# A change to a kernel

A Trainium2 kernel in Tile for eight cores. Each change is traced through the code before it is run; then its result is given, and at the end why.

## The inputs

From the reference program:

~~~python
kernel_name = 'mk_macaron_d1_jaxref_r8_2fffa6'
~~~

The reference program's inputs, by name, type and shape, before any split over the cores:

~~~text
L0_attn_hidden_states: bfloat16 [8, 256, 512]
L0_attn_Wq: bfloat16 [4096, 512]
L0_attn_Wk: bfloat16 [1024, 512]
L0_attn_Wv: bfloat16 [1024, 512]
L0_attn_Wo: bfloat16 [512, 4096]
L0_ffn_router_w: bfloat16 [512, 16]
L0_ffn_router_b: bfloat16 [16]
L0_ffn_router_bias: bfloat16 [16]
L0_ffn_ew1: bfloat16 [16, 512, 128]
L0_ffn_eb1: bfloat16 [16, 128]
L0_ffn_ew2: bfloat16 [16, 512, 128]
L0_ffn_eb2: bfloat16 [16, 128]
L0_ffn_ew3: bfloat16 [16, 128, 512]
L0_ffn_eb3: bfloat16 [16, 512]
L0_ffn_sw1: bfloat16 [512, 256]
L0_ffn_sb1: bfloat16 [256]
L0_ffn_sw2: bfloat16 [512, 256]
L0_ffn_sb2: bfloat16 [256]
L0_ffn_sw3: bfloat16 [256, 512]
L0_ffn_sb3: bfloat16 [512]
~~~

## The kernel

This version passes the check below.

~~~python
import numpy as np
import ml_dtypes
import concourse.tile as tile
import concourse.bass as bass
from concourse import mybir
BF = mybir.dt.bfloat16
F32 = mybir.dt.float32
U32 = mybir.dt.uint32
I32 = mybir.dt.int32
ACTF = mybir.ActivationFunctionType
ALU = mybir.AluOpType
AX = mybir.AxisListType
ET = mybir.EngineType
S, E, H, KV, D = 256, 512, 32, 8, 128
NE, INTER, SI = 16, 128, 256
WARM0 = 40
NS = 5
SCALE = 1.0 / float(np.sqrt(D))
NEG = -1e30
WHY = "an index that max_index found in a row of 16"
WHYN = "a count of 16 flags"
def input_shard_spec():
    return {"L0_attn_hidden_states": (("core_a", "core_b", "hbm"), None, None)}
def kernel(tc, ins, outs):
    nc = tc.nc
    out = outs[0]
    x_in = ins["L0_attn_hidden_states"]
    def I(k):
        h = ins["L0_ffn_" + k]
        return h[tuple(slice(None) for _ in h.shape)]
    Wq, Wk, Wv, Wo = (ins["L0_attn_W" + c] for c in "qkvo")
    inv = 1.0 / (10000.0 ** (np.arange(0, D, 2, dtype=np.float32) / D))
    ang = np.arange(S, dtype=np.float32)[None, :] * inv[:, None]
    ang = np.concatenate([ang, ang], 0)
    sgn = np.concatenate([np.ones((64, 1)), -np.ones((64, 1))], 0)
    tabs = np.stack([np.cos(ang), np.sin(ang) * sgn], 1).astype(ml_dtypes.bfloat16)
    tabs_d = nc.inline_tensor(tabs, name="rope_tabs")
    ii = np.arange(128)
    mA = np.where(ii[None, :] >= ii[:, None], 0.0, NEG)
    mB = np.where(ii[None, :] <= ii[:, None], 0.0, NEG)
    eye = np.eye(128)
    io = np.concatenate([np.tile(np.arange(16)[None], (128, 1)), np.arange(128)[:, None], np.full((128, 1), -0.5)], 1)
    cst = np.concatenate([eye, np.ones((128, 16)), 2 * eye, io], 1).astype(ml_dtypes.bfloat16)
    cst_d = nc.inline_tensor(cst, name="cst_tab")
    msk = np.concatenate([np.tile(mA, 4), np.tile(mB, 4)], 1).astype(ml_dtypes.bfloat16)
    msk_d = nc.inline_tensor(msk, name="msk_tab")
    with (
        tc.sbuf_pool(name="w", bufs=1) as W,
        tc.sbuf_pool(name="a", bufs=1) as A,
        tc.sbuf_pool(name="t", bufs=2) as T,
        tc.psum_pool(name="ps", bufs=4) as PS,
        tc.psum_pool(name="tp", bufs=2) as PT,
        tc.psum_pool(name="acc", bufs=2) as PA,
    ):
        x = [A.tile([128, E], BF, name=f"x{t}") for t in range(2)]
        for t in range(2):
            nc.sync.dma_start(x[t][:], x_in[0, t * 128:(t + 1) * 128, :])
        cs = W.tile([128, 290], BF, name="cs")
        nc.scalar.dma_start(cs[:], cst_d[:])
        ident, ones, ident2 = cs[:, 0:128], cs[:, 128:144], cs[:, 144:272]
        rw = W.tile([128, 4, NE], BF, name="rw")
        nc.scalar.dma_start(rw[:], I("router_w").rearrange("(p c) e -> p c e", c=4))
        rbb = W.tile([128, 2, NE], BF, name="rbb")
        nc.scalar.dma_start(rbb[:, 0, :], I("router_b")[None, :].broadcast_to([128, NE]))
        nc.scalar.dma_start(rbb[:, 1, :], I("router_bias")[None, :].broadcast_to([128, NE]))
        iot = W.tile([128, 18], F32, name="iot")
        nc.vector.tensor_copy(iot[:], cs[:, 272:290])
        iota, iotap, mhalf = iot[:, 0:16], iot[0:16, 16:17], iot[:, 17:18]
        sb = W.tile([2, 2, 128], BF, name="sb")
        nc.gpsimd.dma_start(sb[:, 0, :], I("sb1").rearrange("(a b) -> a b", b=128))
        nc.gpsimd.dma_start(sb[:, 1, :], I("sb2").rearrange("(a b) -> a b", b=128))
        sw1 = W.tile([128, 4, SI], BF, name="sw1")
        sw2 = W.tile([128, 4, SI], BF, name="sw2")
        sw3 = W.tile([128, 2, E], BF, name="sw3")
        nc.sync.dma_start(sw1[:], I("sw1").rearrange("(p c) i -> p c i", c=4))
        nc.sync.dma_start(sw2[:], I("sw2").rearrange("(p c) i -> p c i", c=4))
        nc.sync.dma_start(sw3[:], I("sw3").rearrange("(k p) e -> p k e", p=128))
        eb = W.tile([16, 2, 128], BF, name="eb")
        nc.scalar.dma_start(eb[:, 0, :], I("eb1"))
        nc.scalar.dma_start(eb[:, 1, :], I("eb2"))
        b3 = W.tile([17, E], BF, name="b3")
        nc.scalar.dma_start(b3[0:16, :], I("eb3"))
        nc.scalar.dma_start(b3[16:17, :], I("sb3")[None, :])
        b3x2 = W.tile([17, E], BF, name="b3x2")
        msk_t = W.tile([128, 1024], BF, name="msk")
        mask = [msk_t[:, 0:512], msk_t[:, 512:1024]]
        tabs_t = W.tile([128, 2, S], BF, name="tabs")
        big = W.tile([128, 3, NE, E], BF, name="big")
        bigf = big[:].rearrange("p a b c -> p (a b c)")
        WvT = bigf[:, 0:4096].rearrange("p (c n) -> p c n", c=4)
        WkT = bigf[:, 4096:8192].rearrange("p (c n) -> p c n", c=4)
        WqT = [bigf[:, 8192 + 2048 * g:8192 + 2048 * (g + 1)].rearrange("p (c n) -> p c n", c=4) for g in range(KV)]
        WoT = W.tile([128, KV, 4, E], BF, name="WoT")
        nc.sync.dma_start_transpose(WvT, Wv[:, :])
        nc.sync.dma_start_transpose(WkT, Wk[:, :])
        nc.sync.dma_start_transpose(WqT[0], Wq[0:512, :])
        def load_attn_weights():
            for g in range(1, KV + 4):
                if g < KV:
                    nc.sync.dma_start_transpose(WqT[g], Wq[g * 512:(g + 1) * 512, :])
                if g == 1:
                    nc.scalar.dma_start(tabs_t[:], tabs_d[:])
                    nc.scalar.dma_start(msk_t[:], msk_d[:])
                if g >= 4:
                    nc.sync.dma_start_transpose(WoT[:, g - 4], Wo[:, (g - 4) * 512:(g - 3) * 512])
        def psum(shape, dt, name):
            return PS.tile(shape, dt, name=name, tag="ps")
        zero = W.tile([128, 128], BF, name="zero")
        nc.vector.memset(zero[:], 0.0)
        def warm(n):
            wp = psum([128, 128], F32, "warm")
            for _ in range(n):
                nc.tensor.matmul(wp[:], lhsT=zero[:], rhs=zero[:], start=True, stop=True)
        warm(WARM0)
        sb_ps = psum([128, 4], F32, "sb_ps")
        for j in range(2):
            nc.tensor.matmul(sb_ps[:, 2 * j:2 * j + 2], lhsT=sb[:, j, :], rhs=ident[0:2, 0:2], start=True, stop=True)
        sbT = W.tile([128, 4], F32, name="sbT")
        nc.vector.tensor_copy(sbT[:], sb_ps[:])
        sbh = W.tile([128, 2], F32, name="sbh")
        nc.vector.tensor_scalar(sbh[:], sb_ps[:, 0:2], 0.5, None, ALU.mult)
        def layernorm_steps(src, strided, dst, eps=1e-5):
            st = T.tile([128, 6], F32, name="st")
            nc.vector.bn_stats(st[:], src)
            mv = T.tile([128, 2], F32, name="mv")
            nc.vector.bn_aggr(mv[:], st[:])
            ve = T.tile([128, 1], F32, name="ve")
            nc.vector.tensor_scalar(ve[:], mv[:, 1:2], eps, None, ALU.add)
            yield
            rstd = T.tile([128, 1], F32, name="rstd")
            nc.gpsimd.tensor_tensor(rstd[:], ve[:], mhalf, ALU.pow)
            yield
            xn = T.tile([128, E], BF, name="xn")
            nc.vector.tensor_scalar(xn[:], src, mv[:, 0:1], rstd[:], ALU.subtract, ALU.mult)
            yield
            tp = PT.tile([128, 4, 128], BF, name="tpx", tag="tp")
            for c in range(4):
                src_c = xn[:].rearrange("p (q c) -> p c q", c=4)[:, c, :] if strided else xn[:, c * 128:(c + 1) * 128]
                nc.tensor.transpose(tp[:, c, :], src_c, ident)
            yield
            nc.vector.tensor_copy(dst, tp[:])
        class FFN:
            def __init__(self, srcs, tag, resident, steps=False):
                self.steps = self.route(srcs, tag, resident)
                self.hs = [[] for _ in srcs]
                self.acc = [None] * len(srcs)
                if not steps:
                    for _ in self.steps:
                        pass
            def route(self, srcs, tag, resident):
                self.nt, self.tag, self.resident = len(srcs), tag, resident
                self.n = n = 128 * self.nt
                self.xT = A.tile([128, 4, n], BF, name="xT_" + tag)
                self.gT = A.tile([17, n], BF, name="gT_" + tag)
                cn = None
                gates = []
                for t, src in enumerate(srcs):
                    yield from layernorm_steps(src, True, self.xT[:, :, t * 128:(t + 1) * 128])
                    yield
                    lg = psum([128, NE], F32, "lg")
                    for c in range(4):
                        nc.tensor.matmul(lg[:], lhsT=self.xT[:, c, t * 128:(t + 1) * 128], rhs=rw[:, c, :],
                                         start=(c == 0), stop=(c == 3))
                    yield f"logits{t}"
                    l = T.tile([128, NE], F32, name="l")
                    nc.vector.tensor_tensor(l[:], lg[:], rbb[:, 0, :], ALU.add)
                    nm = T.tile([128, 1], F32, name="nm")
                    nc.vector.tensor_reduce(nm[:], l[:], axis=AX.X, op=ALU.max, negate=True)
                    yield
                    ex = T.tile([128, NE], F32, name="ex")
                    sm = T.tile([128, 1], F32, name="sm")
                    nc.scalar.activation(ex[:], l[:], ACTF.Exp, bias=nm[:], accum_out=sm[:])
                    yield
                    rs = T.tile([128, 1], F32, name="rs")
                    nc.vector.reciprocal(rs[:], sm[:])
                    sc = T.tile([128, NE], F32, name="sc")
                    nc.vector.scalar_tensor_tensor(sc[:], ex[:], rs[:], rbb[:, 1, :], ALU.mult, ALU.add)
                    yield
                    m8 = T.tile([128, 8], F32, name="m8")
                    i8 = T.tile([128, 8], U32, name="i8")
                    nc.vector.max_with_indices(m8[:], i8[:], sc[:])
                    yield
                    oh = T.tile([128, 2, NE], BF, name="oh")
                    nc.vector.tensor_tensor(oh[:], iota[:, None, :].broadcast_to([128, 2, NE]),
                                            i8[:, 0:2, None].broadcast_to([128, 2, NE]), ALU.is_equal)
                    nz = T.tile([128, NE], BF, name="nz")
                    nc.vector.tensor_tensor(nz[:], oh[:, 0, :], oh[:, 1, :], ALU.add)
                    gab = T.tile([128, 2, NE], F32, name="gab")
                    nc.vector.tensor_tensor(gab[:], oh[:], m8[:, 0:2, None].broadcast_to([128, 2, NE]), ALU.mult)
                    gate = T.tile([128, 17], BF, name="gate")
                    nc.gpsimd.memset(gate[:, 16:17], 1.0)
                    nc.vector.tensor_tensor(gate[:, 0:16], gab[:, 0, :], gab[:, 1, :], ALU.add)
                    gates.append((gate, nz))
                yield
                cn = psum([16, NE], F32, "cn")
                for t in range(self.nt):
                    nc.tensor.matmul(cn[:], lhsT=ones, rhs=gates[t][1][:], start=(t == 0), stop=(t == self.nt - 1))
                yield "counted"
                key = T.tile([16, NE], F32, name="key")
                nc.vector.scalar_tensor_tensor(key[:], cn[:], 32.0, iota[0:16, :], ALU.mult, ALU.add)
                idx = A.tile([16, 16], U32, name="idx_" + tag)
                k8 = T.tile([16, 8], F32, name="k8")
                nc.vector.max_with_indices(k8[:], idx[:, 0:8], key[:])
                self.idx = idx
                self.regs = {}
                self.P = A.tile([16, 16], BF, name="P_" + tag)
                nc.vector.tensor_scalar(self.P[:, 0:8], idx[:, 0:8], iotap, None, ALU.is_equal)
                yield
                key2 = T.tile([16, NE], F32, name="key2")
                nc.vector.match_replace(key2[:], k8[:], key[:], -1.0)
                k8b = T.tile([16, 8], F32, name="k8b")
                nc.vector.max_with_indices(k8b[:], idx[:, 8:16], key2[:])
                nc.vector.tensor_scalar(self.P[:, 8:16], idx[:, 8:16], iotap, None, ALU.is_equal)
                yield
                self.nf = T.tile([16, NE], F32, name="nf")
                nact = T.tile([16, 1], F32, name="nact")
                nc.vector.tensor_scalar(self.nf[:], key[:], 31.5, 0.0, ALU.is_gt, ALU.add, accum_out=nact[:])
                self.ni = A.tile([16, 1], I32, name="ni_" + tag)
                nc.vector.tensor_copy(self.ni[:], nact[:])
                yield
                for t in range(self.nt):
                    gps = PT.tile([17, 128], BF, name="gps", tag="tp")
                    nc.tensor.transpose(gps[:], gates[t][0][:], ident)
                    yield
                    nc.vector.tensor_copy(self.gT[:, t * 128:(t + 1) * 128], gps[:])
                self.G = A.tile([128, NE, n], BF, name="G_" + tag, tag={"f1": "qT", "f20": "G", "f21": "kT"}[tag])
                bps = psum([128, 2, 16], F32, "bps")
                for j in range(2):
                    nc.tensor.matmul(bps[:, j, :], lhsT=eb[:, j, :], rhs=self.P[:], start=True, stop=True)
                yield
                self.bT = A.tile([128, 2, 16], F32, name="bT_" + tag)
                nc.vector.tensor_copy(self.bT[:], bps[:])
                self.bh = A.tile([128, 16], F32, name="bh_" + tag)
                nc.vector.tensor_scalar(self.bh[:], bps[:, 0, :], 0.5, None, ALU.mult)
                self.w = {}
            def load_regs(self, s0, n):
                _, vals = nc.values_load_multi_w_load_instructions(
                    self.idx[0:1, s0:s0 + n], engines=[ET.PE] if self.resident else [ET.SP], min_val=0,
                    max_val=NE - 1, skip_runtime_bounds_check_because=WHY)
                for j, v in enumerate(vals):
                    self.regs[s0 + j] = v
                    if self.resident:
                        self.w[s0 + j] = [big[:, k, bass.ds(v, 1), :].rearrange("p o i -> p (o i)") for k in range(3)]
            def load(self, s, e=None):
                e = self.regs[s] if e is None else e
                w = W.tile([128, 3, E], BF, name=f"slot{s}_{self.tag}", tag=f"sl{s}")
                for j, nm in enumerate(("ew1", "ew2")):
                    nc.sync.dma_start(w[:, j, :].rearrange("p (c i) -> p c i", c=4),
                                  I(nm)[bass.ds(e, 1)].rearrange("o (p c) i -> p (o c) i", c=4))
                self.last_load = nc.sync.dma_start(w[:, 2, :], I("ew3")[bass.ds(e, 1)].rearrange("o p e -> p (o e)"))
                self.w[s] = [w[:, k, :] for k in range(3)]
            def gates(self, s0, ns):
                n = self.n
                per = 512 // n
                for s in range(s0, s0 + ns, per):
                    per = min(per, s0 + ns - s)
                    gp = psum([128, per, n], F32, "gp")
                    for j in range(per):
                        nc.tensor.matmul(gp[:, j, :], lhsT=self.P[:, s + j:s + j + 1].broadcast_to([16, 128]),
                                         rhs=self.gT[0:16, :], start=True, stop=True)
                    nc.scalar.copy(self.G[:, s:s + per, :], gp[:])
            def hidden(self, ts, w1, w2, bh, b1, b2, w3, g):
                lo, n = ts[0] * 128, 128 * len(ts)
                hp = psum([128, 2, n], F32, "hp")
                for j, w in enumerate((w1, w2)):
                    for c in range(4):
                        nc.tensor.matmul(hp[:, j, :], lhsT=w(c), rhs=self.xT[:, c, lo:lo + n],
                                         start=(c == 0), stop=(c == 3))
                if not self.resident:
                    s1 = T.tile([128, n], BF, name="s1", bufs=2)
                    nc.scalar.activation(s1[:], hp[:, 0, :], ACTF.Silu, bias=b1)
                    return ts, hp, s1, None, b2, w3, g
                th = T.tile([128, n], F32, name="th", bufs=3)
                nc.scalar.activation(th[:], hp[:, 0, :], ACTF.Tanh, bias=bh, scale=0.5)
                za = T.tile([128, n], F32, name="za", bufs=3)
                nc.scalar.activation(za[:], hp[:, 0, :], ACTF.Identity, bias=b1)
                return ts, hp, za, th, b2, w3, g
            def hidden_fin(self, unit):
                ts, hp, ag, th, b2, w3, g = unit
                n = 128 * len(ts)
                if th is not None:
                    zz = T.tile([128, n], F32, name="zz", bufs=2)
                    nc.vector.scalar_tensor_tensor(zz[:], th[:], 1.0, ag[:], ALU.add, ALU.mult)
                    ag = zz
                hh = T.tile([128, n], BF, name="hh", bufs=4)
                nc.vector.scalar_tensor_tensor(hh[:], hp[:, 1, :], b2, ag[:], ALU.add, ALU.mult)
                if g is not None:
                    hg = T.tile([128, n], BF, name="hg", bufs=5)
                    (nc.gpsimd if self.resident else nc.vector).tensor_tensor(hg[:], hh[:], g, ALU.mult)
                    hh = hg
                for j, t in enumerate(ts):
                    self.hs[t].append((hh[:, j * 128:(j + 1) * 128], w3))
            def down(self, t, first=False):
                for k, (hh, w3) in enumerate(self.hs[t]):
                    nc.tensor.matmul(self.acc[t][:], lhsT=hh, rhs=w3, start=first and k == 0, stop=False)
                self.hs[t] = []
            def shared(self, ts, k):
                if k == 0:
                    for t in ts:
                        self.acc[t] = PA.tile([128, E], F32, name="facc", tag="acc")
                return self.hidden(ts, lambda c: sw1[:, c, k * 128:(k + 1) * 128], lambda c: sw2[:, c, k * 128:(k + 1) * 128],
                                   sbh[:, k:k + 1], sbT[:, k:k + 1], sbT[:, 2 + k:3 + k], sw3[:, k, :], None)
            def slot(self, ts, s):
                w = self.w[s]
                return self.hidden(ts, lambda c: w[0][:, c * 128:(c + 1) * 128], lambda c: w[1][:, c * 128:(c + 1) * 128],
                                   self.bh[:, s:s + 1], self.bT[:, 0, s:s + 1], self.bT[:, 1, s:s + 1], w[2],
                                   self.G[:, s, ts[0] * 128:(ts[-1] + 1) * 128])
            def any_slot(self, i):
                Ps = T.tile([16, 1], BF, name="Ps")
                nc.vector.tensor_copy(Ps[:], self.P[:, bass.ds(i, 1)])
                bs = T.tile([128, 3], F32, name="bs")
                for j in range(2):
                    nc.vector.tensor_copy(bs[:, j:j + 1], self.bT[:, j, bass.ds(i, 1)])
                nc.vector.tensor_copy(bs[:, 2:3], self.bh[:, bass.ds(i, 1)])
                ix = T.tile([1, 1], U32, name="ix")
                nc.vector.tensor_copy(ix[:], self.idx[0:1, bass.ds(i, 1)])
                e = nc.values_load(ix[0:1, 0:1], engines=[ET.PE] if self.resident else [ET.SP], min_val=0,
                                   max_val=NE - 1, skip_runtime_bounds_check_because=WHY)
                if self.resident:
                    w = [big[:, k, bass.ds(e, 1), :].rearrange("p o i -> p (o i)") for k in range(3)]
                else:
                    self.load("x", e)
                    w = self.w["x"]
                n = self.n
                gp = psum([128, n], F32, "gp")
                nc.tensor.matmul(gp[:], lhsT=Ps[:].broadcast_to([16, 128]), rhs=self.gT[0:16, :], start=True, stop=True)
                g = T.tile([128, n], BF, name="g1")
                nc.scalar.copy(g[:], gp[:])
                ts = list(range(self.nt))
                self.hidden_fin(self.hidden(
                    ts, lambda c: w[0][:, c * 128:(c + 1) * 128], lambda c: w[1][:, c * 128:(c + 1) * 128],
                    bs[:, 2:3], bs[:, 0:1], bs[:, 1:2], w[2], g[:]))
                for t in ts:
                    self.down(t)
            def bias3(self, t):
                nc.tensor.matmul(self.acc[t][:], lhsT=self.gT[:, t * 128:(t + 1) * 128], rhs=(b3x2 if self.resident else b3)[:],
                                 start=False, stop=True)
        x2 = [A.tile([128, E], BF, name=f"x2_{t}") for t in range(2)]
        def rest(fs, ni):
            n_act = nc.values_load(ni[0:1, 0:1], min_val=0, max_val=NE, skip_runtime_bounds_check_because=WHYN)
            with tc.If(n_act > NS):
                for f in fs:
                    if f.resident:
                        f.load_regs(NS, 2)
                    f.gates(NS, 2)
                    for s in range(NS, NS + 2):
                        f.hidden_fin(f.slot(list(range(f.nt)), s))
                        for t in range(f.nt):
                            f.down(t)
                with tc.If(n_act > NS + 2):
                    with tc.For_i(NS + 2, n_act, 1) as i:
                        for f in fs:
                            f.any_slot(i)
        f1 = FFN([x[0][:], x[1][:]], "f1", False, steps=True)
        with tc.manual_schedule(engines={ET.PE}):
            for mark in f1.steps:
                if mark == "logits1":
                    with tc.high_priority(-300):
                        sh0 = f1.shared([0, 1], 0)
                if mark == "counted":
                    with tc.high_priority(-300):
                        sh1 = f1.shared([0, 1], 1)
                        f1.hidden_fin(sh0)
            f1.hidden_fin(sh1)
            for t in range(2):
                f1.down(t, True)
                nc.tensor.matmul(f1.acc[t][:], lhsT=ident2, rhs=x[t][:], start=False, stop=False)
        nc.scalar.mul(b3x2[:], b3[:], 2.0)
        f1.load_regs(0, NS + 2)
        for s in range(NS + 2):
            f1.load(s)
        with tc.issue_after(f1.last_load.ins):
            load_attn_weights()
        rest([f1], f1.ni)
        f1.gates(0, NS)
        xaT = A.tile([128, 4, S], BF, name="xaT")
        for s in range(NS):
            f1.hidden_fin(f1.slot([0, 1], s))
        for t in range(2):
            f1.down(t)
            f1.bias3(t)
        for t in range(2):
            for _ in layernorm_steps(f1.acc[t][:], False, xaT[:, :, t * 128:(t + 1) * 128], 4e-5):
                pass
            nc.scalar.activation(x2[t][:], f1.acc[t][:], ACTF.Copy, scale=0.5)
        v = A.tile([128, 2, KV * D], BF, name="v")
        for t in range(2):
            for n in range(2):
                pv = psum([128, 512], F32, "pv")
                for c in range(4):
                    nc.tensor.matmul(pv[:], lhsT=xaT[:, c, t * 128:(t + 1) * 128], rhs=WvT[:, c, n * 512:(n + 1) * 512],
                                     start=(c == 0), stop=(c == 3))
                nc.scalar.copy(v[:, t, n * 512:(n + 1) * 512], pv[:])
        cosb = tabs_t[:, 0:1, :].broadcast_to([128, 2, S])
        sinb = tabs_t[:, 1:2, :].broadcast_to([128, 2, S])
        def proj_rope(w, dst, scale, split=1, add_eng=nc.gpsimd):
            pq = psum([128, 2, S], F32, "pq")
            n = S if split == 1 else 128
            for t in range(split):
                for j in range(2):
                    for c in range(4):
                        nc.tensor.matmul(pq[:, j, t * n:(t + 1) * n], lhsT=w[:, c, j * 128:(j + 1) * 128],
                                         rhs=xaT[:, c, t * n:(t + 1) * n], start=(c == 0), stop=(c == 3))
            raw = T.tile([128, 2, S], BF, name="raw", bufs=5)
            nc.scalar.activation(raw[:], pq[:], ACTF.Copy, scale=scale)
            yield
            qc = T.tile([128, 2, S], BF, name="qc", bufs=3)
            nc.vector.tensor_tensor(qc[:], raw[:], cosb, ALU.mult)
            qs = T.tile([128, 2, S], BF, name="qs", bufs=3)
            nc.vector.tensor_tensor(qs[0:64], raw[64:128], sinb[64:128], ALU.mult)
            nc.vector.tensor_tensor(qs[64:128], raw[0:64], sinb[0:64], ALU.mult)
            add_eng.tensor_tensor(dst, qc[:], qs[:], ALU.add)
        kT = A.tile([128, KV, S], BF, name="kT")
        qT = A.tile([128, H, S], BF, name="qT")
        oacc = {}
        x3 = [A.tile([128, E], F32, name=f"x3_{t}") for t in range(2)]
        def k_proj(j, **kw):
            return proj_rope(WkT[:, :, j * 256:(j + 1) * 256], kT[:, 2 * j:2 * j + 2, :], 1.0, 2, **kw)
        def q_proj(g, j, **kw):
            return proj_rope(WqT[g][:, :, j * 256:(j + 1) * 256], qT[:, g * 4 + 2 * j:g * 4 + 2 * j + 2, :], SCALE, **kw)
        def all_of(*gens):
            for gen in gens:
                for _ in gen:
                    pass
        seq = [(g, 0) for g in range(KV)] + [(g, 1) for g in range(KV)]
        N = len(seq)
        sps, nms, prs, pns, pts, ats = {}, {}, {}, {}, {}, {}
        def scores(i):
            g, b = seq[i]
            qs_, ks_ = b * 128, (1 - b) * 128
            sps[i] = sp = psum([128, 4, 128], F32, "sp")
            nc.tensor.matmul(sp[:].rearrange("p h q -> p (h q)"), lhsT=ident, rhs=mask[b], start=True, stop=True)
            for h in range(4):
                nc.tensor.matmul(sp[:, h, :], lhsT=qT[:, g * 4 + h, qs_:qs_ + 128], rhs=kT[:, g, ks_:ks_ + 128],
                                 start=False, stop=True, skip_group_check=True)
        def rowmax(i):
            nms[i] = nmx = T.tile([128, 4], F32, name="nmx", bufs=4)
            nc.vector.tensor_reduce(nmx[:], sps[i][:], axis=AX.X, op=ALU.max, negate=True)
        def expo(i):
            sp = sps.pop(i)
            nmx = nms.pop(i)
            p = T.tile([128, 4, 128], BF, name="p", bufs=3)
            sums = T.tile([128, 4], F32, name="sums", bufs=4)
            for h in range(4):
                nc.scalar.activation(p[:, h, :], sp[:, h, :], ACTF.Exp, bias=nmx[:, h:h + 1],
                                     accum_out=sums[:, h:h + 1])
            prs[i] = p, sums
        def norm(i):
            p, sums = prs.pop(i)
            rec = T.tile([128, 4], F32, name="rec", bufs=4)
            nc.vector.reciprocal(rec[:], sums[:])
            pns[i] = pn = T.tile([128, 4, 128], BF, name="pn", bufs=3)
            for h in (3, 0, 1, 2):
                (nc.gpsimd if seq[i][1] == 1 and h == 3 else nc.vector).tensor_scalar(pn[:, h, :], p[:, h, :], rec[:, h:h + 1], None, ALU.mult)
        def transp(i):
            pn = pns.pop(i)
            pT_ps = PT.tile([128, 4, 128], BF, name="pT_ps", tag="tp")
            for h in (0, 1, 2, 3):
                nc.tensor.transpose(pT_ps[:, h, :], pn[:, h, :], ident)
            pts[i] = pT = T.tile([128, 512], BF, name="pT", bufs=3)
            nc.scalar.copy(pT[:], pT_ps[:].rearrange("p h q -> p (h q)"))
        def av(i):
            g, b = seq[i]
            ps = PT.tile([128, 4, 128], F32, name="av", tag="tp")
            nc.tensor.matmul(ps[:].rearrange("p h q -> p (h q)"), lhsT=v[:, 1 - b, g * 128:(g + 1) * 128], rhs=pts.pop(i)[:],
                             start=True, stop=True)
            ats[i] = aT = T.tile([128, 4, 128], BF, name="aT", bufs=4)
            if b == 0:
                nc.scalar.copy(aT[:], ps[:])
            else:
                nc.vector.tensor_copy(aT[:], ps[:])
        def wo(i):
            g, b = seq[i]
            aT = ats.pop(i)
            if g == 0:
                oacc[b] = PA.tile([128, E], F32, name="oacc", tag="acc")
                nc.tensor.matmul(oacc[b][:], lhsT=ident, rhs=x2[b][:], start=True, stop=False)
            for h in range(4):
                nc.tensor.matmul(oacc[b][:], lhsT=aT[:, h, :], rhs=WoT[:, g, h, :],
                                 start=False, stop=(g == KV - 1 and h == 3))
            if g == KV - 1:
                nc.scalar.copy(x3[b][:], oacc[b][:])
        def experts(k):
            nm = ("ew1", "ew2", "ew3")[k]
            for e0 in range(0, NE, 4):
                if k < 2:
                    nc.sync.dma_start(big[:, k, e0:e0 + 4, :].rearrange("p e (c i) -> p e c i", c=4),
                                      I(nm)[e0:e0 + 4].rearrange("e (p c) i -> p e c i", c=4))
                else:
                    nc.sync.dma_start(big[:, k, e0:e0 + 4, :], I(nm)[e0:e0 + 4].rearrange("e p n -> p e n"))
        all_of(k_proj(0, add_eng=nc.vector), q_proj(0, 0, add_eng=nc.vector), q_proj(0, 1), q_proj(1, 0), q_proj(1, 1), q_proj(2, 0), q_proj(2, 1))
        f2 = []
        old = []
        with tc.manual_schedule(engines={ET.PE, ET.Activation, ET.DVE, ET.Pool}):
            for i in range(N + 5):
                gens = []
                if 0 <= i < 3:
                    gens.append(k_proj(i + 1))
                if i + 3 < KV:
                    gens += [q_proj(i + 3, 0), q_proj(i + 3, 1)]
                if i < N:
                    scores(i)
                    rowmax(i)
                    expo(i)
                if 0 <= i - 1 < N:
                    norm(i - 1)
                all_of(*old)
                for gen in gens[:1]:
                    next(gen)
                if 0 <= i - 5 < N:
                    wo(i - 5)
                if 0 <= i - 2 < N:
                    transp(i - 2)
                if f2:
                    next(f2[0].steps, None)
                for gen in gens[1:]:
                    next(gen)
                old = gens
                if 0 <= i - 3 < N:
                    av(i - 3)
                if f2:
                    next(f2[0].steps, None)
                if i == KV + 4:
                    f2.append(FFN([oacc[0][:]], "f20", True, steps=True))
                if i in (2, 3, 7):
                    experts((2, 3, 7).index(i))
            all_of(f2[0].steps)
            f2.append(FFN([oacc[1][:]], "f21", True, steps=True))
            chain = f2[1].steps
            f2[0].load_regs(0, NS)
            work = [lambda: f2[0].shared([0], 0), lambda: f2[0].shared([0], 1)]
            work += [lambda s=s: f2[0].slot([0], s) for s in range(NS)]
            work += [lambda: f2[1].shared([0], 0), lambda: f2[1].shared([0], 1)]
            units = []
            f2[0].gates(0, NS)
            for k, job in enumerate(work):
                next(chain, None)
                next(chain, None)
                units.append(job())
                if k > 0:
                    f2[(k - 1) // (NS + 2)].hidden_fin(units[k - 1])
                if k == 3:
                    f2[0].down(0, True)
                elif k > 3:
                    f2[0].down(0)
            f2[1].hidden_fin(units[-1])
            all_of(chain)
            f2[1].gates(0, NS)
            f2[1].down(0, True)
        mine = [A.tile([128, E], BF, name=f"mine{t}") for t in range(2)]
        every = [WoT[:, 2 * t:2 * t + 2].rearrange("p g h e -> p (g h) e") for t in range(2)]
        nimax = A.tile([16, 1], I32, name="nimax")
        nc.vector.tensor_tensor(nimax[:], f2[0].ni[:], f2[1].ni[:], ALU.max)
        rest(f2, nimax)
        def finish(t):
            f2[t].bias3(0)
            nc.vector.scalar_tensor_tensor(mine[t][:], f2[t].acc[0][:], 0.25, x3[t][:], ALU.mult, ALU.add)
        finish(0)
        with tc.collective(replica_groups=[list(range(8))], shared_outs=every, sems=2) as cc:
            def send(t):
                cc.remote_dma_broadcast_einops(every[t], mine[t][:], remote_sem=cc.sems[t], repeat="R p f -> S p R f")
            def store(t):
                nc.sync.dma_start(out[:, t * 128:(t + 1) * 128, :].rearrange("r p e -> p r e"), every[t])
            send(0)
            f2[1].load_regs(0, NS)
            for s in range(NS):
                f2[1].hidden_fin(f2[1].slot([0], s))
            f2[1].down(0)
            finish(1)
            send(1)
            cc.wait_inc(cc.sems[0], 16, acquire=[every[0]])
            store(0)
            cc.wait_inc(cc.sems[1], 16, acquire=[every[1]])
            store(1)
~~~

## The check

Each version is built for the chip and then run in the instruction-level simulator with its race detector on. The run must end, and the outputs must be finite and agree with the reference within bounds. A version can fail by a data race, a semaphore race, a deadlock, NaN or inf, wrong values, a read of memory that it has not written, or a refusal by the build. The simulator fills memory that was never written with NaN and refuses most reads of bytes that still belong to an earlier tile. Tile gives a tile its slot at its first write; tiles of one tag take their slots in the order in which the code first writes them, while other ready work may be reordered; a deadlock over slots is found when the kernel is built.

## Change 1, to the kernel above

~~~diff
--- before.py
+++ after.py
@@ -13,7 +13,7 @@
 ET = mybir.EngineType
 S, E, H, KV, D = 256, 512, 32, 8, 128
 NE, INTER, SI = 16, 128, 256
-WARM0 = 40
+WARM0, WARM1, WARM2, WARM3 = 40, 6, 40, 4
 NS = 5
 SCALE = 1.0 / float(np.sqrt(D))
 NEG = -1e30
@@ -52,17 +52,21 @@
         tc.psum_pool(name="tp", bufs=2) as PT,
         tc.psum_pool(name="acc", bufs=2) as PA,
     ):
+        zero = W.tile([128, 128], BF, name="zero")
+        nc.vector.memset(zero[:], 0.0)
+        tiny = W.tile([128, 1], F32, name="tiny")
+        nc.scalar.activation(tiny[:], zero[:, 0:1], ACTF.Exp)
         x = [A.tile([128, E], BF, name=f"x{t}") for t in range(2)]
         for t in range(2):
             nc.sync.dma_start(x[t][:], x_in[0, t * 128:(t + 1) * 128, :])
         cs = W.tile([128, 290], BF, name="cs")
-        nc.scalar.dma_start(cs[:], cst_d[:])
+        nc.sync.dma_start(cs[:], cst_d[:])
         ident, ones, ident2 = cs[:, 0:128], cs[:, 128:144], cs[:, 144:272]
         rw = W.tile([128, 4, NE], BF, name="rw")
-        nc.scalar.dma_start(rw[:], I("router_w").rearrange("(p c) e -> p c e", c=4))
+        nc.sync.dma_start(rw[:], I("router_w").rearrange("(p c) e -> p c e", c=4))
         rbb = W.tile([128, 2, NE], BF, name="rbb")
-        nc.scalar.dma_start(rbb[:, 0, :], I("router_b")[None, :].broadcast_to([128, NE]))
-        nc.scalar.dma_start(rbb[:, 1, :], I("router_bias")[None, :].broadcast_to([128, NE]))
+        nc.sync.dma_start(rbb[:, 0, :], I("router_b")[None, :].broadcast_to([128, NE]))
+        nc.sync.dma_start(rbb[:, 1, :], I("router_bias")[None, :].broadcast_to([128, NE]))
         iot = W.tile([128, 18], F32, name="iot")
         nc.vector.tensor_copy(iot[:], cs[:, 272:290])
         iota, iotap, mhalf = iot[:, 0:16], iot[0:16, 16:17], iot[:, 17:18]
@@ -72,9 +76,9 @@
         sw1 = W.tile([128, 4, SI], BF, name="sw1")
         sw2 = W.tile([128, 4, SI], BF, name="sw2")
         sw3 = W.tile([128, 2, E], BF, name="sw3")
-        nc.sync.dma_start(sw1[:], I("sw1").rearrange("(p c) i -> p c i", c=4))
-        nc.sync.dma_start(sw2[:], I("sw2").rearrange("(p c) i -> p c i", c=4))
-        nc.sync.dma_start(sw3[:], I("sw3").rearrange("(k p) e -> p k e", p=128))
+        nc.scalar.dma_start(sw1[:], I("sw1").rearrange("(p c) i -> p c i", c=4))
+        nc.scalar.dma_start(sw2[:], I("sw2").rearrange("(p c) i -> p c i", c=4))
+        nc.scalar.dma_start(sw3[:], I("sw3").rearrange("(k p) e -> p k e", p=128))
         eb = W.tile([16, 2, 128], BF, name="eb")
         nc.scalar.dma_start(eb[:, 0, :], I("eb1"))
         nc.scalar.dma_start(eb[:, 1, :], I("eb2"))
@@ -93,20 +97,17 @@
         WoT = W.tile([128, KV, 4, E], BF, name="WoT")
         nc.sync.dma_start_transpose(WvT, Wv[:, :])
         nc.sync.dma_start_transpose(WkT, Wk[:, :])
-        nc.sync.dma_start_transpose(WqT[0], Wq[0:512, :])
         def load_attn_weights():
-            for g in range(1, KV + 4):
+            for g in range(KV + 4):
                 if g < KV:
                     nc.sync.dma_start_transpose(WqT[g], Wq[g * 512:(g + 1) * 512, :])
-                if g == 1:
+                if g == 0:
                     nc.scalar.dma_start(tabs_t[:], tabs_d[:])
                     nc.scalar.dma_start(msk_t[:], msk_d[:])
                 if g >= 4:
                     nc.sync.dma_start_transpose(WoT[:, g - 4], Wo[:, (g - 4) * 512:(g - 3) * 512])
         def psum(shape, dt, name):
             return PS.tile(shape, dt, name=name, tag="ps")
-        zero = W.tile([128, 128], BF, name="zero")
-        nc.vector.memset(zero[:], 0.0)
         def warm(n):
             wp = psum([128, 128], F32, "warm")
             for _ in range(n):
@@ -282,7 +283,7 @@
                     zz = T.tile([128, n], F32, name="zz", bufs=2)
                     nc.vector.scalar_tensor_tensor(zz[:], th[:], 1.0, ag[:], ALU.add, ALU.mult)
                     ag = zz
-                hh = T.tile([128, n], BF, name="hh", bufs=4)
+                hh = T.tile([128, n], BF, name="hh", tag="hh" if g is not None else "hhs", bufs=4)
                 nc.vector.scalar_tensor_tensor(hh[:], hp[:, 1, :], b2, ag[:], ALU.add, ALU.mult)
                 if g is not None:
                     hg = T.tile([128, n], BF, name="hg", bufs=5)
@@ -290,13 +291,14 @@
                     hh = hg
                 for j, t in enumerate(ts):
                     self.hs[t].append((hh[:, j * 128:(j + 1) * 128], w3))
-            def down(self, t, first=False):
+            def down(self, t, stop=False):
                 for k, (hh, w3) in enumerate(self.hs[t]):
-                    nc.tensor.matmul(self.acc[t][:], lhsT=hh, rhs=w3, start=first and k == 0, stop=False)
+                    nc.tensor.matmul(self.acc[t][:], lhsT=hh, rhs=w3, start=False,
+                                     stop=stop and k == len(self.hs[t]) - 1)
                 self.hs[t] = []
             def shared(self, ts, k):
-                if k == 0:
-                    for t in ts:
+                for t in ts:
+                    if self.acc[t] is None:
                         self.acc[t] = PA.tile([128, E], F32, name="facc", tag="acc")
                 return self.hidden(ts, lambda c: sw1[:, c, k * 128:(k + 1) * 128], lambda c: sw2[:, c, k * 128:(k + 1) * 128],
                                    sbh[:, k:k + 1], sbT[:, k:k + 1], sbT[:, 2 + k:3 + k], sw3[:, k, :], None)
@@ -332,14 +334,15 @@
                     bs[:, 2:3], bs[:, 0:1], bs[:, 1:2], w[2], g[:]))
                 for t in ts:
                     self.down(t)
-            def bias3(self, t):
+            def bias3(self, t, stop=False):
                 nc.tensor.matmul(self.acc[t][:], lhsT=self.gT[:, t * 128:(t + 1) * 128], rhs=(b3x2 if self.resident else b3)[:],
-                                 start=False, stop=True)
+                                 start=False, stop=stop)
         x2 = [A.tile([128, E], BF, name=f"x2_{t}") for t in range(2)]
         def rest(fs, ni):
             n_act = nc.values_load(ni[0:1, 0:1], min_val=0, max_val=NE, skip_runtime_bounds_check_because=WHYN)
             with tc.If(n_act > NS):
                 for f in fs:
+                    held, f.hs = f.hs, [[] for _ in f.hs]
                     if f.resident:
                         f.load_regs(NS, 2)
                     f.gates(NS, 2)
@@ -347,42 +350,64 @@
                         f.hidden_fin(f.slot(list(range(f.nt)), s))
                         for t in range(f.nt):
                             f.down(t)
+                    f.hs = held
                 with tc.If(n_act > NS + 2):
                     with tc.For_i(NS + 2, n_act, 1) as i:
                         for f in fs:
+                            held, f.hs = f.hs, [[] for _ in f.hs]
                             f.any_slot(i)
+                            f.hs = held
         f1 = FFN([x[0][:], x[1][:]], "f1", False, steps=True)
-        with tc.manual_schedule(engines={ET.PE}):
+        def f1_route():
             for mark in f1.steps:
                 if mark == "logits1":
                     with tc.high_priority(-300):
                         sh0 = f1.shared([0, 1], 0)
+                        warm(8)
                 if mark == "counted":
                     with tc.high_priority(-300):
                         sh1 = f1.shared([0, 1], 1)
                         f1.hidden_fin(sh0)
             f1.hidden_fin(sh1)
             for t in range(2):
-                f1.down(t, True)
-                nc.tensor.matmul(f1.acc[t][:], lhsT=ident2, rhs=x[t][:], start=False, stop=False)
-        nc.scalar.mul(b3x2[:], b3[:], 2.0)
+                nc.tensor.matmul(f1.acc[t][:], lhsT=ident2, rhs=x[t][:], start=True, stop=False)
+        with tc.manual_schedule(engines={ET.PE}):
+            f1_route()
         f1.load_regs(0, NS + 2)
         for s in range(NS + 2):
             f1.load(s)
         with tc.issue_after(f1.last_load.ins):
             load_attn_weights()
         rest([f1], f1.ni)
-        f1.gates(0, NS)
         xaT = A.tile([128, 4, S], BF, name="xaT")
-        for s in range(NS):
-            f1.hidden_fin(f1.slot([0, 1], s))
-        for t in range(2):
-            f1.down(t)
-            f1.bias3(t)
-        for t in range(2):
-            for _ in layernorm_steps(f1.acc[t][:], False, xaT[:, :, t * 128:(t + 1) * 128], 4e-5):
-                pass
-            nc.scalar.activation(x2[t][:], f1.acc[t][:], ACTF.Copy, scale=0.5)
+        with tc.manual_schedule(engines={ET.PE, ET.DVE}):
+            f1.gates(0, NS)
+            for t in range(2):
+                f1.down(t)
+                f1.bias3(t)
+            units = []
+            for s in range(NS):
+                if s < 3:
+                    warm(WARM1)
+                units.append(f1.slot([0, 1], s))
+                if s > 0:
+                    for t in range(2):
+                        f1.down(t)
+                    f1.hidden_fin(units[s - 1])
+            f1.hidden_fin(units[-1])
+            warm(8)
+            lns = []
+            for t in range(2):
+                f1.down(t, stop=True)
+                nc.scalar.activation(x2[t][:], f1.acc[t][:], ACTF.Copy, scale=0.5)
+                lns.append(layernorm_steps(f1.acc[t][:], False, xaT[:, :, t * 128:(t + 1) * 128], 4e-5))
+            for k in range(3):
+                for ln in lns:
+                    next(ln)
+            warm(WARM2)
+            for ln in lns:
+                for _ in ln:
+                    pass
         v = A.tile([128, 2, KV * D], BF, name="v")
         for t in range(2):
             for n in range(2):
@@ -413,7 +438,7 @@
         kT = A.tile([128, KV, S], BF, name="kT")
         qT = A.tile([128, H, S], BF, name="qT")
         oacc = {}
-        x3 = [A.tile([128, E], F32, name=f"x3_{t}") for t in range(2)]
+        x3 = [A.tile([128, E], BF, name=f"x3_{t}") for t in range(2)]
         def k_proj(j, **kw):
             return proj_rope(WkT[:, :, j * 256:(j + 1) * 256], kT[:, 2 * j:2 * j + 2, :], 1.0, 2, **kw)
         def q_proj(g, j, **kw):
@@ -479,7 +504,7 @@
                 nc.tensor.matmul(oacc[b][:], lhsT=aT[:, h, :], rhs=WoT[:, g, h, :],
                                  start=False, stop=(g == KV - 1 and h == 3))
             if g == KV - 1:
-                nc.scalar.copy(x3[b][:], oacc[b][:])
+                nc.scalar.activation(x3[b][:], oacc[b][:], ACTF.Copy, scale=4.0)
         def experts(k):
             nm = ("ew1", "ew2", "ew3")[k]
             for e0 in range(0, NE, 4):
@@ -520,6 +545,8 @@
                     av(i - 3)
                 if f2:
                     next(f2[0].steps, None)
+                if i == KV:
+                    nc.vector.tensor_scalar(b3x2[:], b3[:], 2.0, None, ALU.mult)
                 if i == KV + 4:
                     f2.append(FFN([oacc[0][:]], "f20", True, steps=True))
                 if i in (2, 3, 7):
@@ -530,43 +557,52 @@
             f2[0].load_regs(0, NS)
             work = [lambda: f2[0].shared([0], 0), lambda: f2[0].shared([0], 1)]
             work += [lambda s=s: f2[0].slot([0], s) for s in range(NS)]
-            work += [lambda: f2[1].shared([0], 0), lambda: f2[1].shared([0], 1)]
             units = []
             f2[0].gates(0, NS)
             for k, job in enumerate(work):
                 next(chain, None)
                 next(chain, None)
                 units.append(job())
+                if k == 0:
+                    nc.tensor.matmul(f2[0].acc[0][:], lhsT=ident, rhs=x3[0][:], start=True, stop=False)
+                f2[0].down(0)
+                warm(WARM3)
                 if k > 0:
-                    f2[(k - 1) // (NS + 2)].hidden_fin(units[k - 1])
-                if k == 3:
-                    f2[0].down(0, True)
-                elif k > 3:
-                    f2[0].down(0)
-            f2[1].hidden_fin(units[-1])
+                    f2[0].hidden_fin(units[k - 1])
+            f2[0].hidden_fin(units[-1])
+            f2[1].acc[0] = PA.tile([128, E], F32, name="facc", tag="acc")
+            nc.tensor.matmul(f2[1].acc[0][:], lhsT=ident, rhs=x3[1][:], start=True, stop=False)
+            f2[0].down(0)
             all_of(chain)
-            f2[1].gates(0, NS)
-            f2[1].down(0, True)
+            f2[1].bias3(0)
         mine = [A.tile([128, E], BF, name=f"mine{t}") for t in range(2)]
         every = [WoT[:, 2 * t:2 * t + 2].rearrange("p g h e -> p (g h) e") for t in range(2)]
         nimax = A.tile([16, 1], I32, name="nimax")
         nc.vector.tensor_tensor(nimax[:], f2[0].ni[:], f2[1].ni[:], ALU.max)
         rest(f2, nimax)
-        def finish(t):
-            f2[t].bias3(0)
-            nc.vector.scalar_tensor_tensor(mine[t][:], f2[t].acc[0][:], 0.25, x3[t][:], ALU.mult, ALU.add)
-        finish(0)
         with tc.collective(replica_groups=[list(range(8))], shared_outs=every, sems=2) as cc:
             def send(t):
                 cc.remote_dma_broadcast_einops(every[t], mine[t][:], remote_sem=cc.sems[t], repeat="R p f -> S p R f")
             def store(t):
                 nc.sync.dma_start(out[:, t * 128:(t + 1) * 128, :].rearrange("r p e -> p r e"), every[t])
-            send(0)
-            f2[1].load_regs(0, NS)
-            for s in range(NS):
-                f2[1].hidden_fin(f2[1].slot([0], s))
-            f2[1].down(0)
-            finish(1)
+            with tc.manual_schedule(engines={ET.PE, ET.Activation, ET.DVE}):
+                f2[1].load_regs(0, NS)
+                f2[1].gates(0, NS)
+                work = [lambda: f2[1].shared([0], 0), lambda: f2[1].shared([0], 1)]
+                work += [lambda s=s: f2[1].slot([0], s) for s in range(NS)]
+                units = []
+                for k, job in enumerate(work):
+                    units.append(job())
+                    if k == 0:
+                        f2[0].bias3(0, True)
+                        nc.scalar.activation(mine[0][:], f2[0].acc[0][:], ACTF.Copy, scale=0.25)
+                        send(0)
+                    f2[1].down(0)
+                    if k > 0:
+                        f2[1].hidden_fin(units[k - 1])
+                f2[1].hidden_fin(units[-1])
+                f2[1].down(0, stop=True)
+                nc.scalar.activation(mine[1][:], f2[1].acc[0][:], ACTF.Copy, scale=0.25)
             send(1)
             cc.wait_inc(cc.sems[0], 16, acquire=[every[0]])
             store(0)
~~~

### Trace

1. The diff, in order.
- New warm-up constants. `zero` and its memset move to the front. A new `tiny` takes an Exp of one zero column.
- `cs`, `rw` and `rbb` loads move to sync, and `sw1/2/3` to scalar. `WqT[0]` joins `load_attn_weights`.
- `hidden_fin`: a shared unit's `hh` gets its own tag `hhs`, 4 buffers.
- `down` and `bias3` trade `first` for `stop`. `shared` allocates `acc` only where it is None.
- `rest` swaps `f.hs` for empty lists inside the `If` and inside the loop.
- `f1` opens its accumulators with the `ident2` matmul, and its slots are pipelined under a manual PE and DVE order.
- `x3` becomes bf16, scaled by 4. `b3x2` is written by VectorE at `i == KV`.
- `f2[0]` opens with `ident @ x3[0]`. `f2[1]` opens early, and its shared units, gates and slots move inside the collective. `mine` becomes an ACT copy scaled by 0.25.

2. Front hunk. `zero` is memset before `tiny` reads `zero[:, 0:1]`, and Tile orders that pair. `tiny` is SBUF and nobody reads it. The moved loads write the same tiles. `WqT[0]` is `bigf[:, 8192:10240]`, first read by `q_proj(0, 0)`, which the code writes after `load_attn_weights()`. All transposes still issue from sync, one stream. The Trainium skill warns of two transposing streams; here there is one.

3. Does each accumulator start exactly once, before any add? For f1, `shared` at "logits1" makes `acc[0]` and `acc[1]`; at "counted" they are not None, so no second pair appears. The first write is `lhsT=ident2, rhs=x[t][:], start=True`, and no `down` precedes it, since the route only appends to `hs`. The skill's PSUM page says `first_mm` clears the bits of the whole bank and overwrites. Each `[128, E]` F32 tile is 2048 bytes, one bank of its own, so no other group is cleared.

4. Are f1's shared units lost or doubled by `rest`? At `rest`, `f1.hs[t]` holds sh0 and sh1. In the `If`, `held` keeps them, and the new lists take slots 5 and 6, each drained by `down`. `f.hs = held` restores the two. The For body does the same around `any_slot`, which drains itself. After `rest`, `f1.down(t)` adds sh0 and sh1 once, on the taken and untaken path alike. Their `hh` tiles must outlive the `If`: they have tag `hhs`, two live of four, while slot units use `hh`. The tag change closes the slot deadlock that a shared tag could have caused.

5. f1 slot loop. s=0: hp0, no fin. s=1: hp1, empty `down`, fin(0). s=2: `down` adds unit 0, fin(1). s=4: adds unit 2, fin(3). After the loop fin(4), so `hs` has units 3 and 4; `down(stop=True)` stops on index 1. Units 0 to 4 are each added once, and `bias3` once. `s1` has 2 buffers: units s and s-1 are live, and s1 of s+1 needs fin(s-1), which depends on nothing later.

6. Do PSUM `ps` slots (4) lock up? At worst hp(s-1), hp(s), a `warm` tile and a gate tile are live. `warm` has no reader and frees after its last matmul; gate tiles need only an ACT copy. `fin(s-1)` needs only hp(s-1) and ACT's output, so even a PE wait for that slot resolves.

7. Two interleaved layernorms: `st`, `mv`, `ve`, `rstd` and `xn` have two buffers and two live users. Three `next` calls reach the yield after `xn`; the remainder does transposes and copies, one after the other. `tpx` has two slots of `tp`. Closed.

8. f2 scale. `x3 = 4 * oacc`, the accumulator holds 4·x3 + 2·ffn (tanh form gives twice silu, `b3x2` gives twice the bias), and 0.25 times that is x3 + 0.5·ffn, the old formula. `x3` in bf16 adds one rounding before a bf16 output. ident and `x3` are both bf16, legal operands. `b3x2` is written at i=8, read first by `f2[1].bias3(0)` after the loop. `x3[0]` is written at i=12, `x3[1]` at i=20, both ahead of their matmuls.

9. `acc` slots, 2 buffers, in code order: facc f1 ×2, oacc[0], oacc[1], facc f20, facc f21. f20's takes the slot of oacc[0], whose readers (`x3[0]`, f20's layernorm) are finished by `all_of(f2[0].steps)`. f21's first write comes after seven trips of two chain steps. The layernorm's last read of `src` is the `xn` step, the third resumption of the chain. No cycle.

10. f2[0] loop, 7 jobs: k=2 adds unit 0, k=6 adds unit 4 and fins 5; then fin(6) and `down` drains 5 and 6. `ps` with chain: hp(k-1), lg, hp(k), warm make four; fin(k-1) on DVE follows `warm` but does not wait on it. `hs` is empty when `rest(f2, nimax)` runs, both accumulators are started, and `f2[1].bias3` has run once.

11. `f2[1].gates(0, NS)` now follows `rest`. So is `G_f21` first written inside an `If`? Yes, by `f.gates(NS, 2)`, columns 5 and 6; columns 0 to 4 come later from `gates(0, NS)`. Each column is written before its `slot` reads it, on both paths. The slot's earlier owner, `kT`, was last read by scores at i=15, and ACT's later softmax, `x3[1]` and hidden work already depends on subsequent PE work. f1's G likewise starts inside its `If`, though without an earlier owner.

12. Collective block. `load_regs(0, NS)` precedes slots 0 to 4. `shared` finds `acc[0]` set. At k=0, `f2[0].bias3(0, True)` closes the group, ACT reads it into `mine[0]`, then `send(0)`. `every` is the first half of `WoT`, whose last reader is `wo(15)`; new work reads `big`, `sw1`–`sw3` and G, not `WoT`. The last `down(stop=True)` drains units 5 and 6 before `mine[1]`. ACT may read PSUM and write SBUF bf16.

13. Space: `hhs` adds 4×512 = 2048 bytes, `x3` gives back 2×1024 = 2048, `tiny` a padded few. Net growth is negligible.

14. Nothing found fails. The riskiest access is `G_f21` first written under a conditional, closed by `gates(0, NS)` covering columns 0–4 before use. Next is the pending shared units across `rest`, closed by `held` and the `hhs` tag. The forecast is a pass, with a remaining doubt over slot ordering under the manual schedules.

Verdict before the run: it passes the check (chance of passing: 77 in 100).

### Result

The version passed the check.

## Why change 1 passed

A near version deadlocked:

~~~text
concourse.bass_interp.DeadlockException: Deadlock detected!
Tile hh_455 (needed by I-439, BassTileConditionalBlock from kernel.py::343) is waiting for a slot of tag 'hh' (without tag= or offset=, a tile's tag is its name) of pool 't' (bufs=4); only 2 of that tag's slots are held (by hh_331, hh_366), but this control-flow block can't start until as many are free as its body uses.
If the tiles on a line above must be live at the same time, raise bufs= for their tag or give some of them another tag.
Core 0, ins I-531, InstMatmult from kernel.py::260 deadlocked waiting for instruction I-462, InstMatmult from kernel.py::268 to start in instruction I-531
[cut]
~~~

From that version to this one:

~~~diff
--- before.py
+++ after.py
@@ -284,5 +284,5 @@
                     nc.vector.scalar_tensor_tensor(zz[:], th[:], 1.0, ag[:], ALU.add, ALU.mult)
                     ag = zz
-                hh = T.tile([128, n], BF, name="hh", bufs=4)
+                hh = T.tile([128, n], BF, name="hh", tag="hh" if g is not None else "hhs", bufs=4)
                 nc.vector.scalar_tensor_tensor(hh[:], hp[:, 1, :], b2, ag[:], ALU.add, ALU.mult)
                 if g is not None:
~~~

The weak place is the two shared units of `f1` that stay in `f1.hs` across `rest([f1], f1.ni)`. The route makes both `hh` tiles before `rest`, but their reader, `f1.down(t)`, now comes after it. The `tc.If` body itself writes `hh` through `f.hidden_fin(f.slot(...))` and `f.any_slot(i)`.

The message states the deciding rule: a control-flow block "can't start until as many are free as its body uses". In the near version, shared and slot units use one tag `hh` with `bufs=4`. Two slots are held by `hh_331` and `hh_366`, the two shared units, since the code writes no other `hh` tile before this block, and the block needs more than the two left. The holders are released only by the `f1.down(t)` matmuls, which the code writes after the block and which add to the same `f1.acc` tiles as the block's own matmuls, so neither side moves.

The line `tag="hh" if g is not None else "hhs"` separates them. Shared units pass `None` as `g` and take `hhs`; slot units pass a gate and take `hh`. No `hh` tile is then live when the block starts, so all four are free.

In the kernel before the change the single tag was safe because `f1.down(t, True)` consumed both units before `rest`. For `f2` both versions drain: `f2[0].down(0)` empties its list before `rest(f2, nimax)`, and `f2[1]`'s shared units are now made after it.

On a chip. No chip run of this version is shown, and a pass in the simulator leaves that open.

The trace in hindsight. Step 4 decided it: shared units outlive the `If`, and the separate tag "closes the slot deadlock that a shared tag could have caused". It did not count what the block reserves; the message supplies the rule, though not the number.

Step 10's "`ps` with chain: hp(k-1), lg, hp(k), warm make four" holds at k=2, where the sixth resumption of the chain writes `lg`. Step 1 is false in saying that the slots of `f2[1]` move inside the collective: slots 0 to 4 were already there, and only its shared units and `gates(0, NS)` move in. It is also loose on `bias3`, which had no `first` to trade and only gains `stop`.

Step 9's "after seven trips of two chain steps" is right: the tile is first written after the seven jobs.

The pass settles, for the simulator, the doubt over slot ordering under the manual schedules, including `acc` and `ps`.

To carry over. When a change moves the reader of a pool tile past a Tile `If` or loop whose body writes the same tag, count the slots held across the block and the slots the body needs, since the block waits for all of its own before it starts.
